# A change to a kernel

A Trainium2 kernel in raw Bass. Each change is traced through the code before it is run; then its result is given, and at the end why.

## The inputs

From the reference program:

~~~python
kernel_name = 'mk_seq_postln_d1_jaxref_r8_fb465f'
_drawn_inputs = setup_inputs
def setup_inputs(seed: int=0):
    np.random.seed(seed)
    _w = jnp.asarray
    def _L0_attn_setup():
        import jax, jax.numpy as jnp
        import numpy as np
        HEADS = 16
        DIM_HEAD = 64
        HEIGHT = 16
        KERNEL = 5
        DILATION = 1
        ALPHA = 32 ** 2
        def stable_softmax(t, axis=-1, alpha=ALPHA):
            t = t / alpha
            t = t - jax.lax.stop_gradient(jnp.max(t, axis=axis, keepdims=True))
            return jax.nn.softmax(t * alpha, axis=axis)
        key = jax.random.key(seed)
        ks = jax.random.split(key, 5)
        b, n, dim = (4, 4097, 128)
        inner = HEADS * DIM_HEAD
        x = jax.random.normal(ks[0], (b, n, dim), dtype=jnp.float32)
        w_qkv = jax.random.normal(ks[1], (dim, 3 * inner), dtype=jnp.float32) * dim ** (-0.5)
        w_out = jax.random.normal(ks[2], (inner, dim), dtype=jnp.float32) * inner ** (-0.5)
        b_out = jax.random.normal(ks[3], (dim,), dtype=jnp.float32) * 0.02
        w_th = jax.random.normal(ks[4], (HEADS, HEADS), dtype=jnp.float32) * HEADS ** (-0.5)
        return {'x': x, 'w_qkv': w_qkv, 'w_out': w_out, 'b_out': b_out, 'w_th': w_th}
    _L0_attn_in = _L0_attn_setup()
    def _L0_ffn_setup():
        import jax, jax.numpy as jnp
        import numpy as np
        EPS = 1e-08
        def _ternary_linear(x, w):
            alpha = jnp.mean(jnp.abs(w))
            w_t = jnp.sign(w) * (jnp.abs(w) > 0.5 * alpha).astype(w.dtype)
            w_q = w + jax.lax.stop_gradient(w_t - w)
            d = x.shape[-1]
            rms = jnp.sqrt(jnp.sum(x * x, axis=-1, keepdims=True)) / jnp.sqrt(jnp.asarray(d, x.dtype))
            x_norm = x / (rms + EPS)
            return jnp.einsum('bsd,fd->bsf', x_norm, w_q)
        key = jax.random.key(seed)
        k1, k2, k3 = jax.random.split(key, 3)
        d_model, d_ff = (128, 512)
        B, S = (4, 512)
        x = jax.random.normal(k1, (B, S, d_model), dtype=jnp.float32)
        w_up = jax.random.normal(k2, (d_ff, d_model), dtype=jnp.float32) * 0.02
        w_down = jax.random.normal(k3, (d_model, d_ff), dtype=jnp.float32) * 0.02
        return {'x': x, 'w_up': w_up, 'w_down': w_down}
    _L0_ffn_in = _L0_ffn_setup()
    _d = {'L0_attn_x': _L0_attn_in['x'], 'L0_attn_w_qkv': _L0_attn_in['w_qkv'], 'L0_attn_w_out': _L0_attn_in['w_out'], 'L0_attn_b_out': _L0_attn_in['b_out'], 'L0_attn_w_th': _L0_attn_in['w_th'], 'L0_ffn_w_up': _L0_ffn_in['w_up'], 'L0_ffn_w_down': _L0_ffn_in['w_down']}
    _x0 = _d['L0_attn_x']
    _d['L0_attn_x'] = jax.random.normal(jax.random.fold_in(jax.random.key(seed), 1), (2, 1024, 128), dtype=_x0.dtype)
    del _x0
    return _d
def setup_inputs(seed=0):
    import zlib
    import numpy as np
    out = dict(_drawn_inputs(seed))
    spreads = {}
    factors = {'L0_attn_b_out': 2.782}
    for name, (base, spread) in spreads.items():
        noise = np.random.default_rng([zlib.crc32(name.encode()), seed]).standard_normal(out[name].shape)
        drawn = base * np.exp(spread * noise) if base else spread * noise
        out[name] = jnp.asarray(drawn.astype(out[name].dtype))
    for name, factor in factors.items():
        out[name] = (out[name] * factor).astype(out[name].dtype)
    return out
~~~

## The kernel

This version passes the check below. Parts that the changes do not touch are left out, as marked.

~~~python
import concourse.bass as bass
from concourse import mybir
from contextlib import ExitStack
F32 = mybir.dt.float32
F32R = mybir.dt.float32r
BF16 = mybir.dt.bfloat16
ALU = mybir.AluOpType
ACT = mybir.ActivationFunctionType
AX = mybir.AxisListType
RADD = bass.bass_isa.ReduceOp.add
B, N, D = 2, 1024, 128
H, DH = 16, 64
# ... lines 13 to 15 left out
BLK = 16
SEG = BLK + 1
WIN = 3 * SEG - 1
PITCH = 64
IL = 8
ITER_TOK = 512
ITERS = B * N // ITER_TOK
IBLK = ITER_TOK // BLK
CHUNK = 256
CBLK = CHUNK // BLK
CPAIR = CBLK // 2
STEP_BLK = 4
SLOTS = IBLK // STEP_BLK
TILES = 2 * STEP_BLK
NEG = -float(2.0 ** 100)
LEAD = 2 * BLK
SCALE = float(DH) ** -0.5
EPS_LN, EPS_RMS = 1e-5, 1e-8
TPI = ITER_TOK // P
CT = CHUNK // P
# ... lines 36 to 42 stand in the diff
def attention_ffn(nc, x, w_qkv, w_out, b_out, w_th, w_up, w_down, out, pt_rows):
    ctx = ExitStack()
    with ctx:
        def sb(name, shape, dt=F32):
            return ctx.enter_context(nc.sbuf_tensor(name, shape, dt))
        def sem(name):
            return ctx.enter_context(nc.semaphore(name))
# ... lines 50 to 73 left out
        xw = [sb(f"xw{i}", [P, CPAIR, 2, P], F32R) for i in range(2)]
# ... lines 75 to 81 left out
        gT, gTh, gTl = [sb("gT", [P, FT, CHUNK])], [sb("gTh", [P, FT, CHUNK], F32R)], [sb("gTl", [P, FT, CHUNK], F32R)]
# ... lines 83 to 96 left out
        with ExitStack() as prep:
            def pb(name, shape, dt=F32):
                return prep.enter_context(nc.sbuf_tensor(name, shape, dt))
# ... lines 100 to 105 left out
            R = pb("R", [P, H, P])
# ... lines 107 to 109 left out
        with ExitStack() as last:
            high5 = last.enter_context(nc.sbuf_tensor("gTh5", [P, FT, CHUNK], F32R))
            low5 = last.enter_context(nc.sbuf_tensor("gTl5", [P, FT, CHUNK], F32R))
            gT.append(last.enter_context(nc.sbuf_tensor("gT6", [P, FT, CHUNK], F32)))
            gTh.append(last.enter_context(nc.sbuf_tensor("gTh6", [P, FT, CHUNK], F32R)))
            gTl.append(last.enter_context(nc.sbuf_tensor("gTl6", [P, FT, CHUNK], F32R)))
            gT.append(last.enter_context(nc.sbuf_tensor("gT5", [P, FT, CHUNK], F32)))
            gTh.append(high5)
            gTl.append(low5)
            gsq = last.enter_context(nc.sbuf_tensor("gsq", [P, FT, CHUNK], F32))
            for n in range(6, 8):
                x1n.append(last.enter_context(nc.sbuf_tensor(f"x1n{n}", [P, CT, P], F32)))
                y2.append(last.enter_context(nc.sbuf_tensor(f"y2_{n}", [P, CT, P], F32)))
        with ExitStack() as attention:
            def ab(name, shape, dt=F32):
                return attention.enter_context(nc.sbuf_tensor(name, shape, dt))
# ... lines 126 to 129 left out
            AT = ab("AT", [P, 2, 512], F32R)
# ... lines 131 to 135 left out
        bank = [ctx.enter_context(nc.psum_tensor(f"bank{i}", [P, 512], F32)) for i in range(8)]
        S_BANK, F_BANK, Y_BANK, T_BANK, C_BANK, O_BANK = 0, [1, 3], [2, 3], 4, [5, 6], 7
# ... lines 138 to 149 left out
        s_Y, s_Ye = sem("s_Y"), sem("s_Ye")
        s_S, s_max, s_sub, s_exp, s_sum, s_rec, s_norm = map(sem, (
            "s_S", "s_max", "s_sub", "s_exp", "s_sum", "s_rec", "s_norm"))
        s_T, s_ATh, s_ATl = map(sem, ("s_T", "s_ATh", "s_ATl"))
        s_C, s_CTh, s_CTl = map(sem, ("s_C", "s_CTh", "s_CTl"))
        s_O = sem("s_O")
        s_xr = [sem("s_xr"), sem("s_xr_last")]
        f_stage, f_aT, f_res, f_st, f_var, f_vin, f_roots, f_den, f_scales, f_ratio, f_x1n = map(sem, (
            "f_stage", "f_aT", "f_res", "f_st", "f_var", "f_vin", "f_roots", "f_den", "f_scales", "f_ratio", "f_x1n"))
        f_xT, f_xTh, f_xTl, f_up, f_gelu, f_gh, f_gl, f_sq, f_sum = map(sem, (
            "f_xT", "f_xTh", "f_xTl", "f_up", "f_gelu", "f_gh", "f_gl", "f_sq", "f_sum"))
        f_dn, f_dS, f_back, f_hss, f_hroot, f_hden, f_weight, f_floor, f_y2, f_st2, f_agg2, f_var2, f_rstd2, f_out = map(sem, (
            "f_dn", "f_dS", "f_back", "f_hss", "f_hroot", "f_hden", "f_weight", "f_floor", "f_y2", "f_st2", "f_agg2", "f_var2",
            "f_rstd2", "f_out"))
# ... lines 164 to 180 left out
        def fill_no(kind, i):
            return next(n for n, f in enumerate(ALLF) if f[:2] == (kind, i)) + 1
# ... lines 183 to 193 left out
        def need(eng, semaphore, count):
            if count > 0:
                eng.wait_ge(semaphore, count)
        def pieces(I, par):
            n = 0
            for q in range(2):
                for a in range(3):
                    s0 = 1 + (I % 2) * ITER_TOK + par * CHUNK + BLK * (q + a - 2)
# ... lines 202 to 204 left out
        def landed(c):
            return 16 * sum(pieces(*divmod(d, 2)) for d in range(c + 1))
# ... lines 207 to 209 left out
            return 16 * sum(row_parts(m) for m in range(n + 1))
        def own(n):
            return n - 4 if n >= CHUNKS - 2 else n % 2
# ... lines 213 to 227 stand in the diff
        def at_bank(n):
            return bank[AT_BANK.get(n, F_BANK[1])]
        def xt_bank(n):
            return bank[XT_BANK.get(n, F_BANK[1])]
        def dn_bank(n):
# ... lines 233 to 244 stand in the diff
            return [8 * (i // 2) + i % 2 + 2 * k for k in range(4)]
        def pair(b):
            return heads(b // 2)[2 * (b % 2):2 * (b % 2) + 2]
# ... lines 248 to 250 left out
        def Y_out(b, chunk_par, h0):
            return Yb[chunk_par][:, :, IL * h0:IL * h0 + 2 * IL].rearrange("p t (h i) -> p h t i", i=IL)
        def ct_view(buf, sc, q):
# ... lines 254 to 260 stand in the diff
        @block.sync
        def _(sp):
            def wk_load(half):
# ... lines 264 to 278 left out
            def window(I, par):
                b = I // 2
                for q in range(2):
                    for a in range(3):
                        s0 = 1 + (I % 2) * ITER_TOK + par * CHUNK + BLK * (q + a - 2)
                        own = slice(64 * q + SEG * a, 64 * q + SEG * a + BLK)
                        if s0 < 1:
                            sp.dma_start(raw[own, 0, :], zrow[0:BLK, :]).then_inc(s_raw, 16)
                            first, last = 1, CPAIR
                        elif s0 + CHUNK > N:
                            rest = min(BLK, N - s0 - (CPAIR - 1) * 2 * BLK)
                            tail = s0 + (CPAIR - 1) * 2 * BLK
                            sp.dma_start(raw[own.start:own.start + rest, CPAIR - 1, :], x[b, tail:tail + rest, :]).then_inc(s_raw, 16)
                            if rest < BLK:
                                sp.dma_start(raw[own.stop - 1:own.stop, CPAIR - 1, :], x[b, 0:1, :]).then_inc(s_raw, 16)
                            first, last = 0, CPAIR - 1
                        else:
                            first, last = 0, CPAIR
                        src = x[b, s0 + 2 * BLK * first:s0 + 2 * BLK * last, :].rearrange("(m s) c -> s m c", s=2 * BLK)
                        sp.dma_start(raw[own, first:last, :], src[0:BLK]).then_inc(s_raw, 16)
                    if I % 2 == 0 and par == 0:
                        row = 64 * q + BLK
                        sp.dma_start(raw[row:row + SEG + 1:SEG, :, :],
# ... lines 302 to 363 left out
        def _(pool):
# ... lines 365 to 370 left out
            nc.gpsimd.memset(xT17[:, 0:3:2, 0:2, 0:BLK], 0.0).then_inc(s_zero, 1)
# ... lines 372 to 376 left out
            for r in range(2):
                for f in range(2):
                    own = m[0:IL, r, f, :, 2 * SEG:WIN]
                    nc.gpsimd.affine_select(out=own, in_=own, compare_op=ALU.is_ge, fill=NEG, base=IL * f,
                                            pattern=[[0, 2], [-1, BLK]], channel_multiplier=1).then_inc(s_mask, 1)
                    nc.gpsimd.memset(m[0:IL, r, f, :, 2 * SEG - 1:2 * SEG], NEG)
            for f in range(2):
                nc.gpsimd.memset(m[0:IL, 0, f, :, 0:BLK], NEG)
                nc.gpsimd.memset(m[0:IL, 0, f, 0, SEG:SEG + BLK], NEG).then_inc(s_mask, 1)
# ... lines 386 to 392 left out
            def rows_high(c):
                pool.wait_ge(s_raw, landed(c))
                need(pool, s_C, 8 * (c - 1))
                nc.gpsimd.tensor_copy(xw[c % 2][used, :, 0, :], raw[used, :, :]).then_inc(s_xwh, 1)
            def rows_low(c):
                pool.wait_ge(s_xwh, c + 1)
                nc.gpsimd.tensor_tensor(xw[c % 2][used, :, 1, :], raw[used, :, :], f32(xw[c % 2][used, :, 0, :]),
# ... lines 400 to 409 left out
            def variance_roots(n):
                pool.wait_ge(f_vin, n + 1)
                need(pool, f_ratio, n - 1)
                tt(roots[n % 2][:, :, :], var_in[n % 2][:, :, :], exps[:, 1, :].unsqueeze(1).broadcast_to([P, 2, CT]),
                   ALU.pow).then_inc(f_roots, 1)
            def hidden_low(n, t):
                pool.wait_ge(f_gh, 2 * n + t + 1)
                need(pool, f_dn, n)
                o = slice(2 * t, 2 * t + 2)
                tt(gTl[gset(n)][:, o, :], gT[gset(n)][:, o, :], f32(gTh[gset(n)][:, o, :]), ALU.subtract).then_inc(f_gl, 1)
            def hidden_root(n):
                pool.wait_ge(f_hss, n + 1)
                tt(hroot[:, :], hss[:, :], exps[:, 1, :], ALU.pow).then_inc(f_hroot, 1)
            def last_root(n):
                pool.wait_ge(f_var2, n + 1)
                need(pool, f_out, CT * (n - 1))
# ... lines 426 to 432 stand in the diff
                        hidden_root(n)
                normalise(s)
                for n, k in ffn(s):
                    if k == 0:
                        variance_roots(n)
                    if k == 6:
                        last_root(n)
                if s % 4 == 1 and s < STEPS - 4:
# ... lines 441 to 451 stand in the diff
            last_root(6)
            last_root(7)
        @block.scalar
        def _(act):
# ... lines 456 to 463 left out
            def fills(fs):
                for kind, i, bk, who in fs:
# ... lines 466 to 470 left out
                    elif kind == "w":
                        copy(wT[:, 4 * i:4 * i + 4, :], bank[bk][:, :].rearrange("p (t c) -> p t c", t=4)).then_inc(s_eva, 1)
                    elif kind == "g":
# ... lines 474 to 476 left out
                    elif kind == "p":
                        hs = heads(i)
                        copy(PT[:, hs[0]:hs[-1] + 1:2, :], bank[bk][:, :].rearrange("p (t c) -> p t c", t=4)).then_inc(s_eva, 1)
                    elif kind == "m":
                        o = Mh[:, :, 32 * i:32 * i + 32].rearrange("p h (a b) -> p a h b", b=IL)
                        copy(o, bank[bk][:, :].rearrange("p (a h b) -> p a h b", a=4, b=IL)).then_inc(s_eva, 1)
                    elif kind == "t" and i == 0:
                        copy(wuT[:, :], bank[bk][:, :]).then_inc(s_eva, 1)
                    elif kind == "t":
                        copy(wdT[:, :, :], bank[bk][:, :].rearrange("p (t c) -> p t c", t=4)).then_inc(s_eva, 1)
            fills(FILLS)
            for b in range(8):
                act.wait_ge(s_Y, b + 1)
                copy(Y_first(b), bank[Y_BANK[b % 2]][:, :].rearrange("p (h t i) -> p h t i", h=2, i=IL)).then_inc(s_Ye, 1)
                if b % 2 == 1:
                    fills(BETWEEN[b // 2])
                if b == 3:
                    act.wait_ge(s_evd, read_no("D", "x", 0))
                    copy(xT17[:, 0, 2:IBLK + 2, 0:BLK], bank[0][:, :].rearrange("p (u s) -> p u s", s=BLK))
                    copy(xT17[:, 1, 0:2, 0:BLK], bank[0][:, 512 - LEAD:512].rearrange("p (u s) -> p u s", s=BLK)).then_inc(s_keys, 1)
            def ct_hi(s):
                if s % 4 == 0:
                    need(act, s_O, s // 4 - 1)
# ... lines 500 to 502 left out
            def at_hi(s):
                act.wait_ge(s_T, s + 1)
                copy(AT[:, 0, :], bank[T_BANK][:, :]).then_inc(s_ATh, 1)
            def y_out(s, b):
                if s < STEPS - 4:
                    if s % 4 == 0 and b == 0:
                        need(act, s_S, s)
                    part = 8 + 2 * s + b
                    act.wait_ge(s_Y, part + 1)
                    copy(Y_out(b, part // 8 % 2, 2 * (part % 8)),
                         bank[y_bank(s, b)][:, :].rearrange("p (h t i) -> p h t i", h=2, i=IL)).then_inc(s_Ye, 1)
            def stage(n):
                need(act, f_aT, n)
                add_bias = lambda o, i: nc.scalar.activation(o, i, ACT.Identity, bias=b_sb[:, 0:1])
                if n % 4 < 3:
                    act.wait_ge(s_O, n + 1)
                    add_bias(attnS[:, :], bank[O_BANK][:, 0:CHUNK]).then_inc(f_stage, 1)
                else:
                    add_bias(attnS[:, CHUNK - 1:CHUNK], bosT[:, n // 4:n // 4 + 1])
                    act.wait_ge(s_O, n + 1)
                    add_bias(attnS[:, 0:CHUNK - 1], bank[O_BANK][:, 0:CHUNK - 1]).then_inc(f_stage, 1)
            def x1_hi(n):
                act.wait_ge(f_xT, n + 1)
                need(act, f_up, 2 * n)
                copy(x1Th[:, :], xt_bank(n)[:, 0:CHUNK]).then_inc(f_xTh, 1)
            def gelu(n, t):
                act.wait_ge(f_up, 2 * n + t + 1)
                if n < 5:
                    need(act, f_ss, n)
                elif n == 7:
                    act.wait_ge(f_gl, 10)
                nc.scalar.activation(gT[gset(n)][:, 2 * t:2 * t + 2, :], up_bank(n, t)[:, :].rearrange("p (f c) -> p f c", f=2),
                                     ACT.Gelu).then_inc(f_gelu, 1)
            def hidden_high(n, t):
                act.wait_ge(f_gelu, 2 * n + t + 1)
                need(act, f_dn, {5: 0, 6: 0, 7: 5}.get(n, n))
                o = slice(2 * t, 2 * t + 2)
                copy(gTh[gset(n)][:, o, :], gT[gset(n)][:, o, :]).then_inc(f_gh, 1)
# ... lines 541 to 551 stand in the diff
                act.wait_ge(f_dn, n + 1)
                need(act, f_back, n)
                copy(dS[:, :], dn_bank(n)[:, 0:CHUNK]).then_inc(f_dS, 1)
            def result(n):
                act.wait_ge(f_shift2, n + 1)
                for i in range(CT):
                    nc.scalar.activation(y2[own(n)][:, i, :], y2[own(n)][:, i, :], ACT.Identity, scale=rstd2[n % 2][:, i:i + 1],
                                         bias=shift2[n % 2][:, i:i + 1]).then_inc(f_out, 1)
            for s in range(STEPS):
                if s == LAG + 1:
                    act.wait_ge(s_pt, 32)
                if s == FIRST[0] - 1:
                    act.wait_ge(s_small, 32)
                if LAG < s <= TURN:
                    ct_hi(s - LAG - 1)
                if 0 < s < TURN:
                    y_out(s, 0)
                if LAG <= s <= TURN:
                    at_hi(s - LAG)
                if s == 0 or s == TURN:
                    y_out(s, 0)
                if s >= TURN:
                    ct_hi(s - 2)
                    at_hi(s - 1)
                if s > TURN:
                    y_out(s, 0)
# ... lines 578 to 591 stand in the diff
                    y_out(s, 1)
                if s < len(IN_STEP):
                    fills(IN_STEP[s])
                for n, k in ffn(s):
# ... lines 596 to 635 stand in the diff
            x1_hi(7)
            down_out(6)
            gelu(7, 0)
            hidden_high(7, 0)
            gelu(7, 1)
            hidden_high(7, 1)
# ... lines 642 to 648 stand in the diff
            flat = out.rearrange("b n c -> (b n) c")
            t0 = B * N - P + 1
            act.dma_start(flat[t0:t0 + 112, :], y2[own(7)][0:112, 1, :]).then_inc(f_store[own(7)], 16)
# ... lines 652 to 654 left out
        def _(dve):
# ... lines 656 to 658 left out
            def fills(fs):
                for kind, i, bk, who in fs:
# ... lines 661 to 663 left out
                    if kind == "x":
                        dve.wait_ge(s_eva, read_no("A", kind, i))
                        if i > 0:
                            v.tensor_copy(xT17[:, i, 2:IBLK + 2, 0:BLK], bank[bk][:, :].rearrange("p (u s) -> p u s", s=BLK))
                        if i == 2:
                            v.tensor_copy(xT17[:, i + 1, 0:2, 0:BLK],
                                          bank[bk][:, 512 - LEAD:512].rearrange("p (u s) -> p u s", s=BLK))
                        elif i % 2 == 1:
                            v.tensor_copy(xT17[:, i - 1:i + 1, :, BLK],
# ... lines 673 to 675 left out
                    elif kind == "w":
                        v.tensor_copy(wT[:, 4 * i:4 * i + 4, :], bank[bk][:, :].rearrange("p (t c) -> p t c", t=4)).then_inc(s_evd, 1)
                    elif kind == "g":
# ... lines 679 to 684 left out
                    elif kind == "p":
                        hs = heads(i)
                        v.tensor_copy(PT[:, hs[0]:hs[-1] + 1:2, :], bank[bk][:, :].rearrange("p (t c) -> p t c", t=4)).then_inc(s_evd, 1)
                    elif kind == "m":
# ... lines 689 to 694 left out
                    elif kind == "a":
# ... lines 696 to 699 left out
                    elif kind == "v0":
                        v.tensor_copy(v0T[:, :], bank[bk][:, 0:16]).then_inc(s_evd, 1)
                    elif kind == "bos":
# ... lines 703 to 724 left out
            def ct_lo(s):
                for q in range(2):
                    dve.wait_ge(s_CTh, 2 * s + 1 + q)
                    v.tensor_tensor(ct_view(CTl[s // 4 % 2], s % 4, q), c_view(s, q),
                                    ct_view(f32(CTh[s // 4 % 2][:, :, :]), s % 4, q), ALU.subtract).then_inc(s_CTl, 1)
# ... lines 730 to 733 left out
            def shift(s):
# ... lines 735 to 739 left out
                v.tensor_tensor(E[k][:, :, 0:WIN], scores, mx[k][:, :].unsqueeze(2).broadcast_to([P, TILES, WIN]),
                                ALU.subtract).then_inc(s_sub, 1)
# ... lines 742 to 747 left out
            def residual(n):
                dve.wait_ge(f_aT, n + 1)
                dve.wait_ge(s_xr[n == 7], rows_done(n) if n < 7 else 16 * row_parts(n))
                need(dve, f_x1n, CT * n)
                v.tensor_tensor(res[:, :, :], at_bank(n)[:, 0:CHUNK].rearrange("p (t c) -> p t c", t=CT),
                                xr[n == 7][:, :, :], ALU.add).then_inc(f_res, 1)
                dve.wait_ge(f_res, n + 1)
                for i in range(CT):
                    v.bn_stats(st[:, i, :], res[:, i, :]).then_inc(f_st, 1)
                dve.wait_ge(f_st, CT * (n + 1))
                for i in range(CT):
                    v.bn_aggr(mv[n % 2][:, i, :], st[:, i, :]).then_inc(f_var, 1)
                dve.wait_ge(f_var, CT * (n + 1))
                need(dve, f_roots, n - 1)
                v.tensor_tensor(var_in[n % 2][:, :, :], mv[n % 2][:, :, 1].unsqueeze(1).broadcast_to([P, 2, CT]), eps_ln[:, :, :],
                                ALU.add).then_inc(f_vin, 1)
# ... lines 764 to 777 left out
            def x1_lo(n):
                dve.wait_ge(f_xTh, n + 1)
                v.tensor_tensor(x1Tl[:, :], xt_bank(n)[:, 0:CHUNK], f32(x1Th[:, :]), ALU.subtract).then_inc(f_xTl, 1)
            def hidden_high(n, t):
                dve.wait_ge(f_gelu, 2 * n + t + 1)
                need(dve, f_dn, n)
                o = slice(2 * t, 2 * t + 2)
                v.tensor_copy(gTh[gset(n)][:, o, :], gT[gset(n)][:, o, :]).then_inc(f_gh, 1)
            def hidden_low(n, t):
                dve.wait_ge(f_gh, 2 * n + t + 1)
                need(dve, f_dn, {5: 0, 6: 0, 7: 5}.get(n, n))
                o = slice(2 * t, 2 * t + 2)
                v.tensor_tensor(gTl[gset(n)][:, o, :], gT[gset(n)][:, o, :], f32(gTh[gset(n)][:, o, :]), ALU.subtract).then_inc(f_gl, 1)
            def hidden_sum(n):
                dve.wait_ge(f_ss, n + 1)
                need(dve, f_hroot, n)
                v.tensor_scalar(hss[:, :], ss_bank(n)[:, CHUNK:CHUNK + CT], 1.0 / FF, None, ALU.mult).then_inc(f_hss, 1)
            def second_sum(n):
                dve.wait_ge(f_hroot, n + 1)
                dve.wait_ge(f_back, n + 1)
                dve.wait_ge(f_ratio, n + 1)
                v.scalar_tensor_tensor(out=weight[:, :], in0=hroot[:, :], scalar=EPS_RMS, in1=ratio[:, n % 4, :],
                                       op0=ALU.add, op1=ALU.mult).then_inc(f_weight, 1)
                v.tensor_scalar(hden[:, :], hroot[:, :], EPS_RMS, None, ALU.add).then_inc(f_hden, 1)
                dve.wait_ge(f_weight, n + 1)
                need(dve, f_store[own(n)], stored(n) - 16 * row_parts(n))
                for i in range(CT):
                    v.scalar_tensor_tensor(out=y2[own(n)][:, i:i + 1, :], in0=x1n[own(n)][:, i:i + 1, :],
                                           scalar=weight[:, i:i + 1], in1=dn_bank(n)[:, P * i:P * i + P].unsqueeze(1),
                                           op0=ALU.mult, op1=ALU.add).then_inc(f_y2, 1)
                dve.wait_ge(f_hden, n + 1)
                v.scalar_tensor_tensor(out=floor[:, :], in0=hden[:, :], scalar=EPS_LN, in1=hden[:, :],
                                       op0=ALU.mult, op1=ALU.mult).then_inc(f_floor, 1)
            def second_norm(n):
                for i in range(CT):
                    dve.wait_ge(f_y2, CT * n + 1 + i)
                    v.bn_stats(st2[:, i, :], y2[own(n)][:, i, :]).then_inc(f_st2, 1)
                dve.wait_ge(f_st2, CT * (n + 1))
                for i in range(CT):
                    v.bn_aggr(mv2[n % 2][:, i, :], st2[:, i, :]).then_inc(f_agg2, 1)
                dve.wait_ge(f_agg2, CT * (n + 1))
                need(dve, f_rstd2, n)
                dve.wait_ge(f_floor, n + 1)
                v.tensor_tensor(var2[:, :], mv2[n % 2][:, :, 1], floor[:, :], ALU.add).then_inc(f_var2, 1)
            def result_shift(n):
                dve.wait_ge(f_rstd2, n + 1)
                need(dve, f_out, CT * (n - 1))
                v.scalar_tensor_tensor(out=shift2[n % 2][:, :], in0=mv2[n % 2][:, :, 0], scalar=-1.0, in1=rstd2[n % 2][:, :],
                                       op0=ALU.mult, op1=ALU.mult).then_inc(f_shift2, 1)
            def result(n):
                dve.wait_ge(f_rstd2, n + 1)
                for i in range(CT):
                    v.tensor_scalar(y2[own(n)][:, i, :], y2[own(n)][:, i, :], mv2[n % 2][:, i, 0:1], rstd2[n % 2][:, i:i + 1],
                                    ALU.subtract, ALU.mult).then_inc(f_out7, 1)
            dve.wait_ge(s_eps, 1)
            for s in range(STEPS):
                for n, k in ffn(s):
                    if k == 2:
                        x1_lo(n)
                if s == LAG + 1:
                    dve.wait_ge(s_pt, 32)
                if LAG < s <= TURN:
                    ct_lo(s - LAG - 1)
                if LAG <= s <= TURN:
                    at_lo(s - LAG)
                if s > TURN:
                    ct_lo(s - 2)
                shift(s)
                if s == TURN:
                    ct_lo(s - 2)
                for n, k in ffn(s):
                    if k == 5:
                        dve.wait_ge(f_back, n + 1)
                        hidden_sum(n)
                if s >= TURN:
                    at_lo(s - 1)
                for n, k in ffn(s):
# ... lines 855 to 867 stand in the diff
                if s < 2:
                    absolute_sum(s)
                if s == 2:
# ... lines 871 to 881 stand in the diff
                if s < 2:
                    fills(IN_STEP[s])
                if s == 2:
# ... lines 885 to 887 left out
                    ternary(1)
                if s == 4:
                    fills(IN_STEP[4][:1])
# ... lines 891 to 932 stand in the diff
            result(7)
        @block.tensor
        def _(pe):
            mm = nc.tensor.matmul
            def split3(o, wh, wl, rh, rl, start=True, stop=True, **k):
                mm(o, wh, rh, start=start, stop=False, **k)
                mm(o, wh, rl, start=False, stop=False, **k)
                return mm(o, wl, rh, start=False, stop=stop, **k)
            def y_part(bk, chunk_cols, hs):
                for n, h in enumerate(hs):
                    ins = split3(bank[bk][:, CHUNK * n:CHUNK * (n + 1)], Gh[:, h, :], Gl[:, h, :],
                                 xTh[:, chunk_cols], xTl[:, chunk_cols])
                ins.then_inc(s_Y, 1)
            def fills(fs):
                for kind, i, bk, who in fs:
# ... lines 948 to 952 left out
                    if kind == "x":
                        pe.wait_ge(s_xq[i], 64 if i % 2 else 16)
                        for k in range(4):
                            ins = nc.tensor.transpose(bnk[:, P * k:P * k + P], xq[:, 4 * i + k, :], ident[:, :])
                    elif kind == "w":
# ... lines 958 to 961 left out
                        for k in range(4):
                            c = P * (4 * (i % 2) + k)
                            ins = nc.tensor.transpose(bnk[:, P * k:P * k + P], w_sb[i // 2][:, c:c + P], ident[:, :])
                    elif kind == "g":
                        pe.wait_ge(s_eva, read_no("A", "w", i // 2))
                        pe.wait_ge(s_evd, read_no("D", "w", 2 + i // 2))
                        for k in range(4):
                            h, lo, hi = heads(i - 1)[k] // 2, slice(0, DH), slice(DH, P)
                            pair = mm(even[:, P * k:P * k + P], wT[lo, h, :], wT[lo, 8 + h, :], start=True, stop=True)
                            ins = mm(bnk[:, P * k:P * k + P], wT[hi, h, :], wT[hi, 8 + h, :], start=True, stop=True)
                        pair.then_inc(s_fill, 1)
                    elif kind == "p":
# ... lines 974 to 977 left out
                        for k in range(4):
                            h, lo, hi = heads(i - 1)[k] // 2, slice(0, DH), slice(DH, P)
                            pair = mm(even[:, P * k:P * k + P], wo_p[lo, h, :, :].rearrange("p a b -> p (a b)"),
                                      wT[lo, 16 + h, :], start=True, stop=True)
                            ins = mm(bnk[:, P * k:P * k + P], wo_p[hi, h, :, :].rearrange("p a b -> p (a b)"),
                                     wT[hi, 16 + h, :], start=True, stop=True)
                        pair.then_inc(s_fill, 1)
                    elif kind == "m":
# ... lines 986 to 988 left out
                        for k in range(4):
                            ins = mm(bnk[:, P * k:P * k + P], R[:, 4 * i + k, :], kron[:, :], start=True, stop=True)
                    elif kind == "t":
                        pe.wait_ge(s_tern, 2)
                        for k in range(4):
                            ins = nc.tensor.transpose(bnk[:, P * k:P * k + P], w_ff[:, i, P * k:P * k + P], ident[:, :])
                    elif kind == "a":
                        pe.wait_ge(s_asum, 2)
                        pe.wait_ge(s_ones, 1)
                        ins = mm(bnk[:, 0:2], ones[:, :], tsum[:, 0:2], start=True, stop=True)
                    elif kind == "v0":
                        pe.wait_ge(s_x0T, 16 * B)
                        for k in range(8):
                            for lo in range(0, P, 32):
                                c = P * k + lo
                                ins = mm(bnk[lo:lo + 32, 2 * k:2 * k + 2], w_sb[2][:, c:c + 32], x0T[:, :],
                                         start=True, stop=True)
                    elif kind == "bos":
                        pe.wait_ge(s_evd, read_no("D", "v0", 0))
                        for k in range(8):
                            for lo in range(0, P, 32):
                                ins = mm(bnk[lo:lo + 32, 0:2], wo_sb[:, k, lo:lo + 32], v0T[:, 2 * k:2 * k + 2],
                                         start=(k == 0), stop=(k == 7), skip_group_check=True)
                    ins.then_inc(s_fill, 1)
# ... lines 1013 to 1016 left out
            for b in range(8):
# ... lines 1018 to 1020 left out
                if b >= 2:
                    pe.wait_ge(s_Ye, b - 1)
# ... lines 1023 to 1030 left out
            def transposes(s):
                pe.wait_ge(s_norm, s + 1)
                need(pe, s_ATl, s)
                for r in range(2):
                    for f in range(2):
                        o = bank[T_BANK][:, 256 * r:256 * r + 256].rearrange("p (h s) -> p h s", s=BLK)
                        k = 4 * r + 2 * f
                        ins = nc.tensor.transpose(o[:, :, IL * f:IL * f + IL],
                                                  E[s % 2][:, k:k + 2, :].rearrange("p t w -> p (t w)"), ident[:, :])
                ins.then_inc(s_T, 1)
            def scores(s, sums=()):
                need(pe, s_sub, s)
                if s % 4 == 0:
                    pe.wait_ge(s_Ye, 2 * s + 8)
                j, I = s % SLOTS, s // SLOTS
                for tile in range(TILES):
# ... lines 1047 to 1050 left out
                    for lo in range(0, P, 32):
                        mm(bank[S_BANK][lo:lo + 32, WIN * tile:WIN * tile + WIN], Yb[s // 4 % 2][:, ytile, lo:lo + 32], keys,
                           start=(tile == 0), stop=False, skip_group_check=True)
                for n in sums:
                    pe.wait_ge(f_dS, n + 1)
                    square_sum(n)
                if s % (2 * SLOTS) == 0:
                    ins = mm(bank[S_BANK][:, 0:TILES * WIN], sel[:, :], mask[:, :], start=False, stop=True, skip_group_check=True)
                else:
                    late = slice(2 * SEG - 1, WIN)
                    ins = mm(bank[S_BANK][:, 0:TILES * WIN].rearrange("p (t w) -> p t w", w=WIN)[:, :, late], sel[:, :],
                             mask[:, :].rearrange("p (t w) -> p t w", w=WIN)[:, :, late],
                             start=False, stop=True, skip_group_check=True)
# ... lines 1064 to 1073 stand in the diff
                    m, col = 2 * (s % 4) + r, slice(256 * r, 256 * r + 256)
                    for n, (a, c) in enumerate(((0, 0), (1, 0), (0, 1))):
# ... lines 1076 to 1082 stand in the diff
            def o_part(n, p):
                if p == 0:
                    pe.wait_ge(s_CTl, 8 * (n + 1))
                    need(pe, f_stage, n)
                for h in range(4 * p, 4 * p + 4):
                    ins = split3(bank[O_BANK][:, 0:CHUNK], Mh[:, h, :], Ml[:, h, :], CTh[n % 2][:, h, :], CTl[n % 2][:, h, :],
                                 start=(h == 0), stop=(h == H - 1))
                if p == 3:
# ... lines 1091 to 1100 stand in the diff
            def x1_T(n):
                pe.wait_ge(f_x1n, CT * (n + 1))
                for i in range(CT):
# ... lines 1104 to 1115 stand in the diff
                    w = wuT[:, P * (2 * t + f):P * (2 * t + f) + P]
                    mm(o, w, x1Th[:, :], start=True, stop=False)
                    ins = mm(o, w, x1Tl[:, :], start=False, stop=True)
                ins.then_inc(f_up, 1)
            def down(n):
                o = dn_bank(n)[:, 0:CHUNK]
                for k in range(FT):
                    pe.wait_ge(f_gl, 2 * n + k // 2 + 1)
                    mm(o, wdT[:, k, :], gTh[gset(n)][:, k, :], start=(k == 0), stop=False)
                    ins = mm(o, wdT[:, k, :], gTl[gset(n)][:, k, :], start=False, stop=(k == FT - 1))
                ins.then_inc(f_dn, 1)
            def down_back(n):
                pe.wait_ge(f_dS, n + 1)
                for i in range(CT):
                    ins = nc.tensor.transpose(dn_bank(n)[:, P * i:P * i + P], dS[:, P * i:P * i + P], ident[:, :])
                ins.then_inc(f_back, 1)
            def square_sum(n):
                pe.wait_ge(f_sum, 2 * n + 2)
                need(pe, f_hss, n)
                for i in range(CT):
                    for t in range(FT):
                        for lo in range(0, P, 32):
                            ins = mm(ss_bank(n)[lo:lo + 32, CHUNK + i:CHUNK + i + 1],
                                     squared(n)[:, t, P * i + lo:P * i + lo + 32], ones[:, 0:1],
                                     start=(t == 0), stop=(t == FT - 1), skip_group_check=True)
                ins.then_inc(f_ss, 1)
            def keep_busy(bk, count):
                for i in range(count):
                    mm(bank[bk][:, 0:CHUNK], wuT[:, 0:P], wuT[:, 0:CHUNK], start=True, stop=True)
            def queries(s, b):
                if s < STEPS - 4:
                    pe.wait_ge(s_Ye, 8 + 2 * s + b - (s == 0))
                    c = (s // 4 + 1) % 6
                    y_part(y_bank(s, b), slice(c * CHUNK, c * CHUNK + CHUNK), (4 * (s % 4) + 2 * b, 4 * (s % 4) + 2 * b + 1))
            for s in range(STEPS):
                if 0 < s < TURN:
# ... lines 1152 to 1155 left out
                if LAG <= s <= TURN:
                    transposes(s - LAG)
                if s > TURN:
                    c_part(s - 2)
                scores(s, [n for n, k in ffn(s) if k == 5])
                if s > TURN:
                    transposes(s - 1)
                if s == FIRST[0]:
                    pe.wait_ge(s_evd, read_no("D", "x", 3))
                    pe.wait_ge(s_eva, read_no("A", "t", 1))
                for n, k in ffn(s):
                    if k == 5:
# ... lines 1168 to 1174 stand in the diff
                    queries(s, 0)
                if s == TURN:
                    c_part(s - 2)
                    transposes(s - 1)
                    pe.wait_ge(s_eva, read_no("A", "m", 3))
                    pe.wait_ge(s_evd, read_no("D", "m", 3))
# ... lines 1181 to 1187 stand in the diff
                    if k == 1:
                        x1_T(n)
                if s < len(IN_STEP):
# ... lines 1191 to 1227 stand in the diff
_INS = ["L0_attn_x", "L0_attn_w_qkv", "L0_attn_w_out", "L0_attn_b_out", "L0_attn_w_th", "L0_ffn_w_up", "L0_ffn_w_down"]
def kernel(**inputs):
    import numpy as np
# ... lines 1231 to 1234 left out
    for name in _INS:
        a = np.ascontiguousarray(inputs[name])
        arrays[f"in_{name}"] = a
        args.append(nc.dram_tensor(f"in_{name}", a.shape, mybir.dt.from_np(a.dtype), kind="ExternalInput").ap())
# ... lines 1239 to 1243 left out
~~~

## The check

Each version is built for the chip and then run in the instruction-level simulator with its race detector on. The run must end, and the outputs must be finite and agree with the reference within bounds. A version can fail by a data race, a semaphore race, a deadlock, NaN or inf, wrong values, a read of memory that it has not written, or a refusal by the build. The simulator fills memory that was never written with NaN and refuses most reads of bytes that still belong to an earlier tile.

## Change 1, to the kernel above

~~~diff
--- before.py
+++ after.py
@@ -36,7 +36,7 @@
 CHUNKS = B * N // CHUNK
 STEPS = CHUNKS * 4
 LAG = 2
-O_LAG = 7
+O_LAG = 6
 TURN = 7
 NT = B * N // P
 FT = FF // P
@@ -213,15 +213,16 @@
         def stored(n):
             return 16 * sum(row_parts(m) for m in range(n + 1) if own(m) == own(n))
         def o_parts(s):
-            if s < 28:
-                return [divmod(s - O_LAG, 4)] if s >= O_LAG else []
-            return {28: [(5, 1), (5, 2)], 29: [(5, 3)], 30: [(6, 0)], 31: []}[s]
-        FIRST = [11 + 4 * n for n in range(5)] + [30]
+            if s < TURN:
+                return []
+            early = {7: [(0, 0), (0, 1)], 31: [(6, 1), (6, 2)]}
+            return early.get(s, [divmod(s - O_LAG, 4)])
+        FIRST = [10 + 4 * n for n in range(6)]
         def ffn(s):
-            return [(n, s - first) for n, first in enumerate(FIRST) if -1 <= s - first < (9, 9, 9, 9, 5, 1)[n]]
-        UP_BANK = {5: (0, 2), 6: (0, 2), 7: (6, 5)}
+            return [(n, s - first) for n, first in enumerate(FIRST) if -1 <= s - first < (9, 9, 9, 9, 6, 1)[n]]
+        UP_BANK = {5: (1, 0), 6: (2, 0), 7: (6, 5)}
         AT_BANK = {7: 5}
-        XT_BANK = {5: 4, 7: 5}
+        XT_BANK = {5: 2, 7: 5}
         DN_BANK = {5: 4, 6: 3, 7: 0}
         def up_bank(n, t):
             return bank[UP_BANK.get(n, F_BANK)[t]]
@@ -233,12 +234,10 @@
             return bank[DN_BANK.get(n, F_BANK[0])]
         def ss_bank(n):
             return bank[O_BANK] if n >= 5 else dn_bank(n)
-        def c_bank(s, q):
-            return bank[(0, 2)[q] if s == 31 else C_BANK[q]]
         def y_bank(s, b):
             return Y_BANK[b if s == 0 else 0]
         def squared(n):
-            return gT[0] if n < 4 else gT[2] if n % 2 else gsq
+            return gT[0] if n < 5 else gT[2] if n % 2 else gsq
         def gset(n):
             return {5: 2, 6: 1}.get(n, 0)
         def heads(i):
@@ -254,7 +253,7 @@
             v = buf[:, :, :].rearrange("p h (r q s) -> p h r q s", q=2, s=BLK)
             return v[:, :, 2 * sc:2 * sc + 2, q, :].rearrange("p h r s -> p r h s")
         def c_view(s, q):
-            return c_bank(s, q)[:, :].rearrange("p (r h s) -> p r h s", r=2, s=BLK)
+            return bank[C_BANK[q]][:, :].rearrange("p (r h s) -> p r h s", r=2, s=BLK)
         def f32(ap):
             return ap.bitcast(F32)
         block = ctx.enter_context(nc.Block())
@@ -426,7 +425,7 @@
                 tt(rstd2[n % 2][:, :], var2[:, :], exps[:, 0, :], ALU.pow).then_inc(f_rstd2, 1)
             for s in range(STEPS):
                 for n, k in ffn(s):
-                    if k == 4 and n < 4:
+                    if k == 4:
                         hidden_low(n, 0)
                         hidden_low(n, 1)
                     if k == 5:
@@ -441,11 +440,10 @@
                     rows_high((s + 3) // 4)
                 if s % 4 == 0 and s > 0:
                     rows_low(s // 4)
+            last_root(4)
             variance_roots(6)
             variance_roots(7)
-            hidden_root(4)
             hidden_root(5)
-            last_root(4)
             hidden_root(6)
             last_root(5)
             hidden_root(7)
@@ -541,11 +539,11 @@
             def squares(n, t):
                 act.wait_ge(f_gelu, 2 * n + t + 1)
                 o = slice(2 * t, 2 * t + 2)
-                if n < 4:
+                if n < 5:
                     act.wait_ge(f_gl, 2 * n + t + 1)
                 elif n == 5:
                     act.wait_ge(f_gl, 12)
-                elif n > 5:
+                elif n > 6:
                     act.wait_ge(f_ss, n - 1)
                 nc.scalar.activation(squared(n)[:, o, :], gT[gset(n)][:, o, :], ACT.Square).then_inc(f_sum, 1)
             def down_out(n):
@@ -578,14 +576,14 @@
                 if s < TURN:
                     y_out(s, 1)
                 for n, k in ffn(s):
-                    if k == 4 and n < 4:
+                    if k == 4:
                         squares(n, 0)
                         squares(n, 1)
                 e = E[s % 2][:, :, 0:WIN]
                 act.wait_ge(s_sub, s + 1)
                 nc.scalar.activation(e, e, ACT.Exp).then_inc(s_exp, 1)
                 for n, k in ffn(s):
-                    if k == 2 and n < 4:
+                    if k == 2:
                         gelu(n, 0)
                         gelu(n, 1)
                 if s >= TURN:
@@ -596,40 +594,33 @@
                     if k == -1:
                         stage(n)
                 for n, k in ffn(s):
-                    if k == 4 and n < 4:
+                    if k == 4:
                         down_out(n)
                     if k == 1:
                         x1_hi(n)
-                    if k == 3 and n < 4:
+                    if k == 3:
                         hidden_high(n, 0)
                         hidden_high(n, 1)
-                    if k == 8 and n < 3:
+                    if k == 8:
                         result(n)
+            x1_hi(5)
             ct_hi(30)
             at_hi(31)
-            gelu(4, 0)
+            stage(6)
             ct_hi(31)
-            gelu(4, 1)
-            x1_hi(5)
-            stage(6)
-            hidden_high(4, 0)
-            hidden_high(4, 1)
-            squares(4, 0)
-            squares(4, 1)
             gelu(5, 0)
             gelu(5, 1)
             hidden_high(5, 0)
             hidden_high(5, 1)
-            result(3)
             x1_hi(6)
+            result(4)
             squares(5, 0)
             stage(7)
+            squares(5, 1)
             gelu(6, 0)
             gelu(6, 1)
             hidden_high(6, 0)
             hidden_high(6, 1)
-            down_out(4)
-            squares(5, 1)
             down_out(5)
             squares(6, 0)
             squares(6, 1)
@@ -642,7 +633,6 @@
             squares(7, 0)
             squares(7, 1)
             down_out(7)
-            result(4)
             result(5)
             result(6)
             act.wait_ge(f_out7, 2)
@@ -855,13 +845,6 @@
                     if k == 1:
                         input_scale(n)
                         up_input(n)
-                for n, k in ffn(s):
-                    if k == 5 and n == 3:
-                        second_sum(n)
-                    if k == 6 and n == 3:
-                        second_norm(n)
-                    if k == 0 and n == 5:
-                        residual(n)
                 if s == STEPS - 1:
                     input_scale(5)
                     up_input(5)
@@ -871,11 +854,11 @@
                     below(0)
                 if s == 3:
                     ternary(0)
-                if 4 <= s < O_LAG:
+                if 4 <= s < TURN:
                     fills(IN_STEP[s - 1][-1:])
                 total(s)
                 for n, k in ffn(s):
-                    if k == 5 and n < 3:
+                    if k == 5:
                         second_sum(n)
                     if k == 7:
                         result_shift(n)
@@ -891,42 +874,38 @@
                 if s == 6:
                     fills(IN_STEP[6][-1:])
                 for n, k in ffn(s):
-                    if k == 0 and n < 5:
+                    if k == 0:
                         residual(n)
-                    if k == 6 and n < 3:
+                    if k == 6:
                         second_norm(n)
+            x1_lo(5)
             ct_lo(30)
             at_lo(31)
+            second_norm(4)
             ct_lo(31)
-            x1_lo(5)
             residual(6)
-            hidden_low(4, 0)
-            hidden_low(4, 1)
+            result_shift(4)
+            hidden_low(5, 0)
             input_scale(6)
             up_input(6)
-            hidden_low(5, 0)
             hidden_low(5, 1)
             x1_lo(6)
             residual(7)
             hidden_low(6, 0)
             hidden_low(6, 1)
             input_scale(7)
-            hidden_sum(4)
             up_input(7)
-            second_sum(4)
+            hidden_sum(5)
             x1_lo(7)
-            hidden_sum(5)
-            second_norm(4)
             second_sum(5)
+            second_norm(5)
             hidden_sum(6)
             hidden_low(7, 0)
-            second_norm(5)
             hidden_low(7, 1)
-            result_shift(4)
             second_sum(6)
+            result_shift(5)
             hidden_sum(7)
             second_norm(6)
-            result_shift(5)
             second_sum(7)
             second_norm(7)
             result_shift(6)
@@ -1064,10 +1043,7 @@
                 ins.then_inc(s_S, 1)
             def c_part(s):
                 pe.wait_ge(s_ATl, s + 1)
-                need(pe, s_CTl, 2 * s if s < 31 else 0)
-                if s == 31:
-                    pe.wait_ge(s_sub, STEPS)
-                    pe.wait_ge(s_Ye, 64)
+                need(pe, s_CTl, 2 * s)
                 if s % 4 == 0:
                     pe.wait_ge(s_xwl, s // 4 + 1)
                 for r in range(2):
@@ -1076,7 +1052,7 @@
                         ins = []
                         for q in range(2):
                             row = slice(64 * q, 64 * q + WIN)
-                            ins.append(mm(c_bank(s, q)[:, col], xw[s // 4 % 2][row, m, c, :], AT[row, a, col],
+                            ins.append(mm(bank[C_BANK[q]][:, col], xw[s // 4 % 2][row, m, c, :], AT[row, a, col],
                                           start=(n == 0), stop=(n == 2)))
                 for i in ins:
                     i.then_inc(s_C, 1)
@@ -1091,10 +1067,8 @@
                     ins.then_inc(s_O, 1)
             def attn_back(n):
                 pe.wait_ge(f_stage, n + 1)
-                if n < 5:
+                if n < 6:
                     need(pe, f_gelu, 2 * n)
-                elif n == 6:
-                    pe.wait_ge(f_gelu, 10)
                 for i in range(CT):
                     ins = nc.tensor.transpose(at_bank(n)[:, P * i:P * i + P], attnS[:, P * i:P * i + P], ident[:, :])
                 ins.then_inc(f_aT, 1)
@@ -1104,12 +1078,10 @@
                     ins = nc.tensor.transpose(xt_bank(n)[:, P * i:P * i + P], x1n[own(n)][:, i, :], ident[:, :])
                 ins.then_inc(f_xT, 1)
             def up(n, t):
-                if n < 5 and t == 0:
+                if n < 6 and t == 0:
                     need(pe, f_y2, CT * n)
-                if n == 4 and t == 1:
-                    pe.wait_ge(f_res, 6)
-                if n == 6:
-                    pe.wait_ge(f_gelu, 11 + t)
+                if n == 6 and t == 1:
+                    pe.wait_ge(f_gelu, 12)
                 pe.wait_ge(f_xTl, n + 1)
                 for f in range(2):
                     o = up_bank(n, t)[:, CHUNK * f:CHUNK * f + CHUNK]
@@ -1168,7 +1140,7 @@
                         down_back(n)
                     if k == 0:
                         attn_back(n)
-                    if k == 2 and n < 4 or k == 4 and n == 4:
+                    if k == 2:
                         up(n, 0)
                         up(n, 1)
                 if s == 0 or s >= TURN:
@@ -1181,7 +1153,7 @@
                 for part in o_parts(s):
                     o_part(*part)
                 for n, k in ffn(s):
-                    if k == 4 and n < 4:
+                    if k == 4:
                         down(n)
                 queries(s, 1)
                 for n, k in ffn(s):
@@ -1191,37 +1163,35 @@
                     fills(IN_STEP[s])
                 if LAG <= s < TURN:
                     c_part(s - LAG)
+            x1_T(5)
             c_part(30)
             transposes(31)
-            o_part(6, 1)
-            o_part(6, 2)
+            o_part(6, 3)
             c_part(31)
-            x1_T(5)
-            o_part(6, 3)
+            up(5, 0)
+            up(5, 1)
             attn_back(6)
             o_part(7, 0)
-            up(5, 0)
-            up(5, 1)
             o_part(7, 1)
             o_part(7, 2)
             x1_T(6)
             o_part(7, 3)
             up(6, 0)
             up(6, 1)
+            down(5)
             attn_back(7)
-            down(4)
-            down(5)
-            down_back(4)
-            square_sum(4)
+            down_back(5)
+            square_sum(5)
+            keep_busy(4, 4)
             down(6)
-            down_back(5)
+            square_sum(6)
+            keep_busy(4, 4)
             x1_T(7)
-            square_sum(5)
             down_back(6)
+            keep_busy(4, 6)
             up(7, 0)
             up(7, 1)
-            square_sum(6)
-            keep_busy(2, 5)
+            keep_busy(4, 16)
             down(7)
             square_sum(7)
             down_back(7)
~~~

### Trace

1. Hunks in order.
- `O_LAG` goes 7 to 6.
- `o_parts`, `FIRST` and the `ffn` lengths are rewritten. `UP_BANK` is now 5:(1,0), 6:(2,0), and `XT_BANK[5]` is 2. `DN_BANK` stays `{5: 4, 6: 3, 7: 0}`.
- `c_bank` is gone, so C always uses banks 5 and 6. `squared(4)` is now `gT[0]`.
- Pool: `hidden_low(4)` and `hidden_root(4)` move into the loop, and `last_root(4)` leads the tail.
- Scalar: the waits in `squares` change, the work of chunk 4 enters the loop, and the tail is reordered.
- Vector: the special places for chunk 3 go, and the tail is reordered.
- Tensor: waits change in `c_part`, `attn_back` and `up`. The tail is reordered, and `keep_busy(2,5)` becomes four calls on bank 4.

2. Loop schedule. `o_parts(7)` gives (0,0),(0,1); s=8 gives (0,2); s=9 gives (0,3); s=30 gives divmod(24,4)=(6,0); s=31 gives (6,1),(6,2). The tail adds (6,3) and (7,0..3), so every part occurs once. Could (0,0) at s=7 starve on `s_CTl` >= 8? Vector issues `ct_lo(4)` and `ct_lo(5)` at s=7, so `ct_lo(0..3)` came earlier, and the c_parts behind them are issued earlier on PE. `stage(0)` stands at s=9, where `o_part(0,3)` stands. For n=4, k reaches 5 at s=31. For n=5, k=0 falls at s=30. These counts fit.

3. `c_part(31)` lost `s_sub` and `s_Ye` waits. It now writes banks 5 and 6, whose readers for step 30 are covered by `need(pe, s_CTl, 62)`. `ct_lo(30)` precedes `at_lo(31)` on Vector, so the wait can be met and the old guards for banks 0 and 2 have no object here.

4. `x1_T(5)` writes bank 2. The last Y reader there is `y_out(27,1)`. `scores(28)` waits `s_Ye` >= 2*28+8 = 64, which is exactly that copy. Bank 2 is free.

5. `up(5,0)` writes bank 1, where the output of chunk 4's `down_back` lay. `need(pe, f_y2, 10)` covers `second_sum(4)` reading it. `up(5,1)` writes bank 0, which held scores 31. `transposes(31)` waits `s_norm` 32, which follows exp, which waits `s_sub` 32. Both places are ordered.

6. `attn_back(6)` writes bank 3 with no wait on gelu. `attn_back(5)` at s=30 has waited `f_gelu` 10. The reader after that is `residual(5)`, and `x1_T(5)` waited `f_x1n` 12, downstream of it. `up(6,0)` uses bank 2 after `f_xTl` 7, so `x1_lo(5)` is past. `up(6,1)` uses bank 0 and waits `f_gelu` 12. No fault there.

7. Does `squared(4)=gT[0]` collide? `squares(4,t)` waits `f_gl` 8+t+1, so `hidden_low(4,t)` has read its half. `square_sum(4)` runs in `scores(31)`. The next writer of `gT[0]` is `gelu(7,t)`, which waits `f_up` 15 or 16. `up(7)` stands later on PE than `square_sum(4)`, and the Trainium skill (TensorE: Matmul & The Clock Gate) says matmuls start and complete in program order. `gsq` now serves chunk 6 only, and `squares(7)` waits `f_ss` 6, that is `square_sum(5)`, before it overwrites `gT[2]`.

8. The `last` buffers are opened after `prep` closes and before `attention` opens, so they may share bytes with attention buffers. `gelu(5,0)` writes `gT5` after `f_up` 11, and `up(5,0)` follows `c_part(31)` on PE, so reads of `AT` and `E` are over. Lines 126 to 135 are partly left out; the rest of that overlap is not decided here.

9. Tail deadlock walk. `last_root(4)` waits `f_var2` 5 from `second_norm(4)`, placed before `residual(6)` on Vector. `stage(6)` needs `o_part(6,3)`, issued before `c_part(31)`. `x1_T(6)` needs `up_input(6)`, which needs `hidden_low(5,0)` ahead of it, which needs `hidden_high(5,0)` on Scalar, which stands before `x1_hi(6)`. `result(4)` needs `result_shift(4)`, which stands before `hidden_low(5,0)`. `squares(5,0)` needs `f_gl` 12, reached after `up_input(6)`. No cycle shows in the printed lines.

10. `down(5)` writes `dn_bank(5)`, which is bank 4, the old `T_BANK`. `c_part(31)` waited `s_ATl` 32, after both readers of the transposes, so the write is safe. `down_back(5)` waits `f_dS` 6 and transposes back into `dn_bank(5)[:, P * i:P * i + P]`, i.e. bank 4 columns 0 to 255, then increments `f_back` to 6.

11. Next on PE come `square_sum(5)` and `keep_busy(4, 4)`. What does the latter write? `mm(bank[bk][:, 0:CHUNK], ..., start=True, stop=True)` writes bank 4 columns 0 to 255, all 128 partitions, four times, with `wuT` times `wuT`. It has no wait. The live data at that address is the result of `down_back(5)`.

12. Who reads that result, and is the read ahead of `keep_busy`? `second_sum(5)` uses `in1=dn_bank(n)[:, P * i:P * i + P]`, bank 4, after `f_hroot` 6, `f_back` 6 and `f_weight` 6. `f_hroot` 6 needs `hidden_root(5)` on Pool, which needs `hidden_sum(5)` on Vector, which waits `f_ss` 6 from `square_sum(5)`. `square_sum(5)` is the instruction group immediately before `keep_busy` on PE. PE's only waits before `keep_busy` are those inside `square_sum(5)`: `f_sum` 12 and `f_hss` 5. Neither involves `second_sum(5)`, whose completion is `f_y2` 12. Nothing on PE waits `f_y2` beyond 10, since `up` asks for it only when `n < 6`.

13. So four matmuls overwrite y for chunk 5 while a Vector, Pool, Vector chain is still computing the weight. The second `keep_busy(4, 4)`, then `keep_busy(4, 6)` and `keep_busy(4, 16)`, write bank 4 again with no tie to Vector. The Trainium skill (PSUM — Partial Sum Buffer) also says a TensorE write and a VectorE read on one bank and quadrant at once raise a collision. The old call was on bank 2, which no `DN_BANK` entry names.

14. Remaining places. `down(6)` uses bank 3, whose last reader `x1_lo(6)` is behind `f_xTl` 7. `down(7)` uses bank 0, last read by `gelu(6,1)`; `hidden_high(6,1)` follows that gelu and `down(6)` waits `f_gl` 14, so it is ordered. `square_sum(6)` on bank 7 needs `f_hss` 6, so `hidden_sum(5)` has read first. No second fault is found.

15. Weighing: the unordered pair is `keep_busy(4, ...)` writing bank 4 against `second_sum(5)` reading it, present on every schedule. The values of chunk 5 would also come out wrong, but the race detector should meet the unordered access first. The forecast is a data race.

Verdict before the run: it fails with a data race (chance of passing: 3 in 100).

### Result

The version failed with a data race.

~~~text
PsumBankConflict: PSUM bank conflict (core 0): DVE READ(bank4) and the earlier PE WRITE(bank4) both use PSUM bank 4, partitions 0-31, and nothing orders them: the earlier instruction is PE instruction #2921 and engine DVE is only synchronized with PE instructions through #2901.
Prior Instruction I-5391 :  PE Matmult out=[dt.float32@bank4_set:[[512, 128], [1, 256]]] in=[dt.float32r@wuT_set:[[512, 128], [1, 256]], dt.float32r@wuT_set:[[512, 128], [1, 128]]] start_tensor_calc=True stop_tensor_calc=True tile_size=(128, 128) tile_position=(0, 0) 
Current Instruction I-1972 : DVE TensorScalarPtr wait:S[f_store1]>=80 out=[dt.float32@y2_1_set:[[256, 128], [1, 128]]] in=[dt.float32@x1n1_set:[[256, 128], [1, 128]], dt.float32@weight_set:[[2, 128], [1, 1]], dt.float32@bank4_set:[[512, 128], [1, 128]]] op0=AluOpType.mult reverse0=False op1=AluOpType.add reverse1=False apply_transpose=False is_tensor_scalar_addr=False is_scalar_tensor_tensor=True is_tensor_tensor_scan=False negate_second_output=False  update:S[f_y2]++1
~~~

## Why change 1 failed

Another version passed the same check. Against the failing version:

~~~diff
--- before.py
+++ after.py
@@ -1182,16 +1182,16 @@
             attn_back(7)
             down_back(5)
             square_sum(5)
-            keep_busy(4, 4)
+            keep_busy(1, 4)
             down(6)
             square_sum(6)
-            keep_busy(4, 4)
+            keep_busy(1, 4)
             x1_T(7)
             down_back(6)
-            keep_busy(4, 6)
+            keep_busy(1, 6)
             up(7, 0)
             up(7, 1)
-            keep_busy(4, 16)
+            keep_busy(1, 16)
             down(7)
             square_sum(7)
             down_back(7)
~~~

`dn_bank(5)` is bank 4. `down_back(5)` puts chunk 5's result in columns 0 to 255, and `second_sum(5)` reads it as `in1`. All four `keep_busy(4, ...)` calls write those columns.

The message names the reader: I-1972 writes `y2_1` and reads `bank4`, with `own(5)` = 1. Vector issues `x1_lo(7)` before `second_sum(5)`. That waits `f_xTh` 8, so it follows `x1_hi(7)` and PE's `x1_T(7)`. The first two calls are therefore ordered before the read. `keep_busy(4, 6)` and `keep_busy(4, 16)` come after `x1_T(7)`, and PE waits for no `f_y2` above 10. I-5391 is likely from one of these two; #2901 is likely the end of `x1_T(7)`.

The deciding rule, from the message and the PSUM skill page, is that two engines on one bank and quadrant need an order.

The repair moves all four calls to bank 1. Its last reader, `gelu(5, 0)`, is behind `f_sum` 12, which `square_sum(5)` awaits, and no later code printed uses bank 1. This is a cure. A chip would be harmed: the first two calls replace chunk 5's sums on every schedule (not run), and the later ones can collide. The earlier passing kernel used `keep_busy(2, 5)`, away from every `dn_bank`.

The trace in hindsight. The forecast was right. Steps 10 to 12 decided it: bank 4 holds `down_back(5)`'s result and PE does not await its reader before any of the `keep_busy` calls. The pairing was partly wrong.

Step 12, "PE's only waits before `keep_busy` are those inside `square_sum(5)`": `down_back(5)` also waits `f_dS` 6.

Step 13 is false in "while a Vector, Pool, Vector chain is still computing", taken as the race: `x1_lo(7)` orders the first two calls (4 + 4 matmuls) before `second_sum(5)`. They overwrite in order; only the calls of 6 and 16 are unordered. "With no tie to Vector" is false: `square_sum(6)` waits `f_hss` 6 and `up(7)` waits `f_xTl` 8, though both precede `second_sum(5)`.

Step 8 rested on left-out lines; the repaired version's pass settles that doubt for the checker.

To carry over. When filler matmuls are moved to another PSUM bank, list every result still unread in that bank, and follow the reader's own earlier waits to see which fillers are unordered with it and which overwrite it in order.
